# Decoder layer start-up: batch 2's transposed input staged in the third layer norm's buffer so that its first projection can run earlier

A Trainium2 kernel in raw Bass, reviewed for correctness before it was run.

## The reference

~~~python
import numpy as np
import jax
import jax.numpy as jnp
def _softmax(x, axis=-1):
    return jax.nn.softmax(x, axis=axis)
def _gelu(x):
    return jax.nn.gelu(x, approximate=True)
def _silu(x):
    return jax.nn.silu(x)
def _sigmoid(x):
    return jax.nn.sigmoid(x)
def _layernorm(x, axis=-1, eps=1e-05):
    m = jnp.mean(x, axis=axis, keepdims=True)
    v = jnp.var(x, axis=axis, keepdims=True)
    return (x - m) / jnp.sqrt(v + eps)
def _scatter_add(tgt, idx, src, axis=0):
    return tgt.at[idx].add(src)
def _segment_sum(src, seg, n):
    return jax.ops.segment_sum(src, seg, n)
kernel_name = 'mk_decoder_postln_d1_seqx_r4_d3e54d'
def setup_inputs(seed: int=0):
    np.random.seed(seed)
    _w = jnp.asarray
    def _rec_inputs():
        import jax
        import jax.numpy as jnp
        _rk = jax.random.key(seed)
        x = 0.0001212 + 1 * jax.random.normal(jax.random.fold_in(_rk, 1), (8, 256, 512), jnp.float32)
        _lenS = 256 - jax.random.randint(jax.random.fold_in(_rk, 7), (8,), 0, max(1, 256 // 4) + 1, jnp.int32)
        _lenS2 = 256 - jax.random.randint(jax.random.fold_in(_rk, 8), (8,), 0, max(1, 256 // 4) + 1, jnp.int32)
        _ctx_2048P = jax.random.normal(jax.random.fold_in(_rk, 11), (8, 16, 512), jnp.float32)
        _ctx_2048c = jax.random.dirichlet(jax.random.fold_in(_rk, 511), 0.3 * jnp.ones((16,), jnp.float32), (8, 256))
        _ctx_2048t = jnp.einsum('bsk,bkd->bsd', _ctx_2048c, _ctx_2048P)
        _ctx_2048t = _ctx_2048t * jax.lax.rsqrt(jnp.mean(jnp.square(_ctx_2048t)) + 1e-12) * 0.953939
        ctx_2048 = 0.000173663 + 1.0001 * (_ctx_2048t + 0.3 * jax.random.normal(jax.random.fold_in(_rk, 611), (8, 256, 512), jnp.float32))
        return (x, ctx_2048)
    x, ctx_2048 = _rec_inputs()
    def _L0_attn_setup():
        import jax, jax.numpy as jnp
        import numpy as np
        EPS = 1e-05
        def _linear_scan(a, b):
            def combine(c1, c2):
                a1, b1 = c1
                a2, b2 = c2
                return (a2 * a1, a2 * b1 + b2)
            _, h = jax.lax.associative_scan(combine, (a, b), axis=1)
            return h
        key = jax.random.key(seed)
        ks = jax.random.split(key, 6)
        B, S, D = (4, 1024, 512)
        scale = 1.0 / np.sqrt(D)
        x = jax.random.normal(ks[0], (B, S, D), dtype=jnp.float32)
        Wi = jax.random.normal(ks[1], (D, D), dtype=jnp.float32) * scale
        Wf = jax.random.normal(ks[2], (D, D), dtype=jnp.float32) * scale
        Wg = jax.random.normal(ks[3], (D, D), dtype=jnp.float32) * scale
        w_norm = jnp.ones((D,), dtype=jnp.float32)
        Wo = jax.random.normal(ks[4], (D, D), dtype=jnp.float32) * scale
        return {'x': x, 'Wi': Wi, 'Wf': Wf, 'Wg': Wg, 'w_norm': w_norm, 'Wo': Wo}
    _L0_attn_all = _L0_attn_setup()
    _L0_attn_in = {k: v for k, v in _L0_attn_all.items() if k in ('Wi', 'Wf', 'Wg', 'w_norm', 'Wo')}
    del _L0_attn_all
    def _L0_xattn_setup():
        import jax, jax.numpy as jnp
        import numpy as np
        B_DIM, T_DIM, C_DIM = (16, 256, 512)
        def _wkv(w, u, k, v):
            Bn, Tn, Cn = k.shape
            NEG_INF = jnp.float32(-1e+38)
            def step(carry, kv_t):
                p, q, o = carry
                kt, vt = kv_t
                no = jnp.maximum(o, u + kt)
                A = jnp.exp(o - no)
                E = jnp.exp(u + kt - no)
                y = (A * p + E * vt) / (A * q + E)
                no2 = jnp.maximum(w + o, kt)
                A2 = jnp.exp(w + o - no2)
                E2 = jnp.exp(kt - no2)
                return ((A2 * p + E2 * vt, A2 * q + E2, no2), y)
            init = (jnp.zeros((Bn, Cn), k.dtype), jnp.zeros((Bn, Cn), k.dtype), jnp.full((Bn, Cn), NEG_INF, k.dtype))
            kT = jnp.moveaxis(k, 1, 0)
            vT = jnp.moveaxis(v, 1, 0)
            _, yT = jax.lax.scan(step, init, (kT, vT))
            return jnp.moveaxis(yT, 0, 1)
        key = jax.random.key(seed)
        k1, k2, k3, k4 = jax.random.split(key, 4)
        w = -jnp.exp(jax.random.normal(k1, (C_DIM,), jnp.float32))
        u = jax.random.normal(k2, (C_DIM,), jnp.float32)
        k = jax.random.normal(k3, (B_DIM, T_DIM, C_DIM), jnp.float32)
        v = jax.random.normal(k4, (B_DIM, T_DIM, C_DIM), jnp.float32)
        return {'B': B_DIM, 'T': T_DIM, 'C': C_DIM, 'w': w, 'u': u, 'k': k, 'v': v}
    _L0_xattn_all = _L0_xattn_setup()
    _L0_xattn_in = {k: v for k, v in _L0_xattn_all.items() if k in ('w', 'u')}
    del _L0_xattn_all
    def _L0_ffn_setup():
        import jax, jax.numpy as jnp
        import numpy as np
        QMAX = 127.0
        EPS = 1e-08
        def _quant_dequant(v, axis):
            scale = jnp.max(jnp.abs(v), axis=axis, keepdims=True) / QMAX
            scale = jnp.maximum(scale, EPS)
            q = jnp.clip(jnp.round(v / scale), -QMAX, QMAX)
            return q * scale
        def _ste(v, axis):
            return v + jax.lax.stop_gradient(_quant_dequant(v, axis) - v)
        key = jax.random.key(seed)
        k1, k2, k3 = jax.random.split(key, 3)
        H, I = (512, 1408)
        x = jax.random.normal(k1, (4, 512, H), dtype=jnp.float32)
        w_gate_up = jax.random.normal(k2, (2 * I, H), dtype=jnp.float32) * H ** (-0.5)
        w_down = jax.random.normal(k3, (H, I), dtype=jnp.float32) * I ** (-0.5)
        return {'x': x, 'w_gate_up': w_gate_up, 'w_down': w_down}
    _L0_ffn_all = _L0_ffn_setup()
    _L0_ffn_in = {k: v for k, v in _L0_ffn_all.items() if k in ('w_gate_up', 'w_down')}
    del _L0_ffn_all
    return {'x': x, 'ctx_2048': ctx_2048, 'L0_attn_Wi': _L0_attn_in['Wi'], 'L0_attn_Wf': _L0_attn_in['Wf'], 'L0_attn_Wg': _L0_attn_in['Wg'], 'L0_attn_w_norm': _L0_attn_in['w_norm'], 'L0_attn_Wo': _L0_attn_in['Wo'], 'L0_xattn_w': _L0_xattn_in['w'], 'L0_xattn_u': _L0_xattn_in['u'], 'L0_ffn_w_gate_up': _L0_ffn_in['w_gate_up'], 'L0_ffn_w_down': _L0_ffn_in['w_down']}
def reference(x, ctx_2048, L0_attn_Wi, L0_attn_Wf, L0_attn_Wg, L0_attn_w_norm, L0_attn_Wo, L0_xattn_w, L0_xattn_u, L0_ffn_w_gate_up, L0_ffn_w_down):
    import jax
    import jax.numpy as jnp
    def _L0_attn_ref(x, Wi, Wf, Wg, w_norm, Wo):
        import jax, jax.numpy as jnp
        import numpy as np
        EPS = 1e-05
        def _linear_scan(a, b):
            def combine(c1, c2):
                a1, b1 = c1
                a2, b2 = c2
                return (a2 * a1, a2 * b1 + b2)
            _, h = jax.lax.associative_scan(combine, (a, b), axis=1)
            return h
        i = jnp.einsum('bsd,ed->bse', x, Wi)
        f = jnp.einsum('bsd,ed->bse', x, Wf)
        g = jnp.einsum('bsd,ed->bse', x, Wg)
        logf = jax.nn.log_sigmoid(f)
        a = jnp.exp(logf)
        b = jax.nn.silu(i) * (1.0 - a)
        h = _linear_scan(a, b)
        xg = h * (g * jax.nn.sigmoid(g))
        var = jnp.mean(jnp.square(xg), axis=-1, keepdims=True)
        y = xg * jax.lax.rsqrt(var + EPS) * w_norm
        return jnp.einsum('bse,de->bsd', y, Wo)
    def _L0_xattn_ref(B, T, C, w, u, k, v):
        import jax, jax.numpy as jnp
        import numpy as np
        B_DIM, T_DIM, C_DIM = (16, 256, 512)
        def _wkv(w, u, k, v):
            Bn, Tn, Cn = k.shape
            NEG_INF = jnp.float32(-1e+38)
            def step(carry, kv_t):
                p, q, o = carry
                kt, vt = kv_t
                no = jnp.maximum(o, u + kt)
                A = jnp.exp(o - no)
                E = jnp.exp(u + kt - no)
                y = (A * p + E * vt) / (A * q + E)
                no2 = jnp.maximum(w + o, kt)
                A2 = jnp.exp(w + o - no2)
                E2 = jnp.exp(kt - no2)
                return ((A2 * p + E2 * vt, A2 * q + E2, no2), y)
            init = (jnp.zeros((Bn, Cn), k.dtype), jnp.zeros((Bn, Cn), k.dtype), jnp.full((Bn, Cn), NEG_INF, k.dtype))
            kT = jnp.moveaxis(k, 1, 0)
            vT = jnp.moveaxis(v, 1, 0)
            _, yT = jax.lax.scan(step, init, (kT, vT))
            return jnp.moveaxis(yT, 0, 1)
        return _wkv(w, u, k, v)
    def _L0_ffn_ref(x, w_gate_up, w_down):
        import jax, jax.numpy as jnp
        import numpy as np
        QMAX = 127.0
        EPS = 1e-08
        def _quant_dequant(v, axis):
            scale = jnp.max(jnp.abs(v), axis=axis, keepdims=True) / QMAX
            scale = jnp.maximum(scale, EPS)
            q = jnp.clip(jnp.round(v / scale), -QMAX, QMAX)
            return q * scale
        def _ste(v, axis):
            return v + jax.lax.stop_gradient(_quant_dequant(v, axis) - v)
        I = w_down.shape[1]
        xq = _ste(x, axis=-1)
        w1q = _ste(w_gate_up, axis=-1)
        gate_up = jnp.einsum('bsh,oh->bso', xq, w1q)
        gate, up = (gate_up[..., :I], gate_up[..., I:])
        h = jax.nn.silu(gate) * up
        hq = _ste(h, axis=-1)
        w2q = _ste(w_down, axis=-1)
        return jnp.einsum('bsi,oi->bso', hq, w2q)
    x = _layernorm(x + _L0_attn_ref(x, L0_attn_Wi, L0_attn_Wf, L0_attn_Wg, L0_attn_w_norm, L0_attn_Wo), axis=-1)
    x = _layernorm(x + _L0_xattn_ref(8, 256, 512, L0_xattn_w, L0_xattn_u, x, ctx_2048), axis=-1)
    x = _layernorm(x + _L0_ffn_ref(x, L0_ffn_w_gate_up, L0_ffn_w_down), axis=-1)
    return x
_drawn_inputs = setup_inputs
def setup_inputs(seed=0):
    import zlib
    import numpy as np
    out = dict(_drawn_inputs(seed))
    spreads = {'L0_attn_w_norm': (1.0, 0.2)}
    factors = {}
    for name, (base, spread) in spreads.items():
        noise = np.random.default_rng([zlib.crc32(name.encode()), seed]).standard_normal(out[name].shape)
        drawn = base * np.exp(spread * noise) if base else spread * noise
        out[name] = jnp.asarray(drawn.astype(out[name].dtype))
    for name, factor in factors.items():
        out[name] = (out[name] * factor).astype(out[name].dtype)
    return out
~~~

## The kernel before

This version passed the check below.

Parts that the change does not touch are left out, as marked.

~~~python
import concourse.bass as bass
from concourse import mybir
from contextlib import ExitStack
F32 = mybir.dt.float32
F32R = mybir.dt.float32r
F16 = mybir.dt.float16
BF16 = mybir.dt.bfloat16
ALU = mybir.AluOpType
ACT = mybir.ActivationFunctionType
AX = mybir.AxisListType
P = 128
BATCHES, T, D, I = 8, 256, 512, 1408
DB = D // P
TB = T // P
IB = I // P
TILES = BATCHES * TB
EPS = 1e-5
QMAX = 127.0
QEPS = 1e-8
HALF = 1536.0
ROUND = float(3 * 2 ** 22 + 0x6600)
CHUNKS = [(0, 512), (512, 512), (1024, I - 1024)]
NC = len(CHUNKS)
PARTS = [(0, (IB + 1) // 2), ((IB + 1) // 2, IB // 2)]
UP_LOADS = 2 * IB // 2
LOADS = UP_LOADS + DB
RING = 3
ROWS = 2 * IB + DB
SPREADS = [(0, IB, 6), (IB, 2 * IB, UP_LOADS), (2 * IB, ROWS, LOADS)]
PROJ = 6
U_CAP, U_FREE = 72.0, 16.0
def decoder_layer(nc, xT, x, cT, wfT, wiT, wgT, w_norm, woT, w, u, w_gate_up, w_down, out,
                  scratch):
    ctx = ExitStack()
    with ctx:
        def sb(name, shape, dt=F32):
            return ctx.enter_context(nc.sbuf_tensor(name, shape, dt))
        def sem(name):
            return ctx.enter_context(nc.semaphore(name))
# ... lines 40 to 114 left out
        hqT = sb("hqT", [P, IB, P], BF16)
        z3 = sb("z3", [P, 2, D])
        stats3 = sb("stats3", [P, 6])
        mv3 = sb("mv3", [P, 2, 2])
# ... lines 119 to 121 left out
        shift3 = sb("shift3", [P, 2])
        y3 = z3
        proj_ps = ctx.enter_context(nc.psum_tensor("proj_ps", [P, 2, 512], F32))
        turn_ps = ctx.enter_context(nc.psum_tensor("turn_ps", [P, 1024], F32))
        slot_ps = ctx.enter_context(nc.psum_tensor("slot_ps", [P, 2, 1024], F32))
# ... lines 127 to 130 left out
        def slot_16(s, n):
            return slot_ps[:, s, 0:n // 2].bitcast(F16)
        def part_16(s, part):
            n = PARTS[part][1] * P
            return slot_ps[:, s, part * 512:part * 512 + n // 2].bitcast(F16)
        def scales_ps(k):
            first, end, _ = SPREADS[k]
            return slot_ps[0:end - first, 1, 512:512 + P]
        def blocks(t, h):
            return t[:, h * (DB // 2):(h + 1) * (DB // 2), :]
        def flat_half(t, h):
            return blocks(t, h).rearrange("p c t -> p (c t)")
        def low_halves(ap):
            return ap.bitcast(F16)[:, 0::2]
        def flat(t):
            return t[:, :, :].rearrange("p c t -> p (c t)")
        def load_rows_of(q):
            r = ring[:, q % RING, :]
            if q < UP_LOADS:
                return (r[:, 0:2 * D].rearrange("p (a d) -> p a d", a=2),
                        slice(2 * q, 2 * q + 2))
            return r.rearrange("p (a d) -> p a d", a=1), slice(UP_LOADS + q, UP_LOADS + q + 1)
        gate_buf = ring[:, 2, :]
        def hid_buf(par):
            return ring[:, par, :]
        OUT_PROJ = 3
        staging = {
            (0, 0): x2[:, 0], (0, 1): x2[:, 1],
            (1, 0): num[:, :, :].rearrange("p (t a) c -> p t (a c)", t=2),
            (1, 1): den[:, :, :].rearrange("p (t a) c -> p t (a c)", t=2),
            (2, 0): x1[:, :, :], (2, 1): z3[:, :, :],
            (OUT_PROJ, 0): x2[:, 0], (OUT_PROJ, 1): x2[:, 1],
        }
        halves = list(staging)
        identity_zeroed = sem("identity_zeroed")
        identity_ready = sem("identity_ready")
        consts_ready = sem("consts_ready")
        cols_loaded = sem("cols_loaded")
        half_loaded = {k: sem(f"half_loaded{k[0]}{k[1]}") for k in halves}
        half_high = sem("half_high")
        f_low = sem("f_low")
        ig_low = sem("ig_low")
        wo_low_ready = sem("wo_low_ready")
        biases_ready = sem("biases_ready")
# ... lines 175 to 186 left out
        scales_spread = [sem(f"scales_spread{k}") for k in range(len(SPREADS))]
        xT_loaded = sem("xT_loaded")
        x_loaded = sem("x_loaded")
        x_high_ready = sem("x_high_ready")
        x_low_ready = sem("x_low_ready")
        proj_done = sem("proj_done")
        proj_read = sem("proj_read")
        forget_ready = sem("forget_ready")
        inp_ready = sem("inp_ready")
        forget_cut = sem("forget_cut")
        h_ready = sem("h_ready")
        xg_ready = sem("xg_ready")
        xg_high_ready = sem("xg_high_ready")
# ... lines 200 to 257 left out
        down_done = sem("down_done")
        down_read = sem("down_read")
        z3_ready = sem("z3_ready")
        stats3_ready = sem("stats3_ready")
        mv3_ready = sem("mv3_ready")
        ve3_ready = sem("ve3_ready")
        rstd3_ready = sem("rstd3_ready")
        neg_mean3_ready = sem("neg_mean3_ready")
        shift3_ready = sem("shift3_ready")
        y3_ready = sem("y3_ready")
        out_stored = [sem(f"out_stored{par}") for par in range(2)]
        block = ctx.enter_context(nc.Block())
        @block.sync
        def _(sp):
            def load_xT(b):
                wait(sp, h_ready, b)
                sp.dma_start(forget[:, :, :], xT[b]).then_inc(xT_loaded, 16)
            def load_x(b):
                wait(sp, z1_ready, b * TB)
                sp.dma_start(x_sb[:, :, :], x[b]).then_inc(x_loaded, 16)
            def load_half(k):
                m, half = k
                if m == OUT_PROJ:
                    sp.wait_ge(f_low, half + 1)
                    sp.wait_ge(half_high, half + 1)
                sp.dma_start(staging[k], (wfT, wiT, wgT, woT)[m][:, 2 * half:2 * half + 2, :]
                             ).then_inc(half_loaded[k], 16)
            def load_c(b):
                wait(sp, ev_ready, 2 * b)
                wait(sp, first_ready, b)
                sp.dma_start(c_sb[:, :, :], cT[b]).then_inc(c_loaded, 16)
            def load_rows(q):
                wait(sp, rows_turned, q - RING + 1)
                if q < UP_LOADS:
                    sp.dma_start(ring[:, q % RING, 0:2 * D].rearrange("p (a d) -> p a d", a=2),
                                 w_gate_up[:, 2 * q:2 * q + 2, :]).then_inc(row_loaded[q % RING], 16)
                else:
                    sp.dma_start(ring[:, q % RING, :],
                                 w_down[:, q - UP_LOADS, :]).then_inc(row_loaded[q % RING], 16)
            def load_columns():
                sp.dma_start(w_norm_col[:, :], w_norm).then_inc(cols_loaded, 16)
                sp.dma_start(w_col[:, :], w).then_inc(cols_loaded, 16)
                sp.dma_start(u_col[:, :], u).then_inc(cols_loaded, 16)
            def store_scales(k):
                first, end, loads = SPREADS[k]
                if k < 2:
                    sp.wait_ge(scales_read, k + 1)
                    sp.dma_start(scratch[0, first * P:end * P].rearrange("(r p) -> r p", p=P),
                                 scale_out[0:end - first, k, :]).then_inc(scales_stored[k], 16)
                else:
                    sp.wait_ge(row_scale_ready, loads)
                    sp.dma_start(scratch[0, first * P:end * P].rearrange("(r p) -> p r", p=P),
                                 row_scale[:, first:end],
                                 allow_slow_non_contiguous=True).then_inc(scales_stored[k], 16)
            def spread_scales(k):
                first, end, _ = SPREADS[k]
                sp.wait_ge(scales_stored[k], 16)
                sp.dma_start(scale_rows[:, first * P:end * P],
                             scratch[0:1, first * P:end * P].to_broadcast(
                                 [P, (end - first) * P])).then_inc(scales_spread[k], 16)
            def store(n, b, par):
                sp.wait_ge(y3_ready, n + 1)
                sp.dma_start(out[b, par], y3[:, par, :]).then_inc(out_stored[par], 16)
            def iteration(b):
                load_xT(b + 2)
                load_c(b + 1)
                store(b * TB - 2, b - 1, 0)
# ... lines 325 to 327 left out
            load_half((0, 0))
            load_xT(0)
            load_columns()
            load_half((0, 1))
# ... lines 332 to 334 left out
            load_rows(2)
            load_half((2, 0))
            load_half((2, 1))
            load_rows(3)
            load_x(0)
            load_rows(4)
            load_half((OUT_PROJ, 0))
            load_rows(5)
            load_half((OUT_PROJ, 1))
            load_xT(1)
            for q in range(6, 8):
                load_rows(q)
            store_scales(0)
            load_rows(8)
            load_c(0)
            for q in range(9, 13):
                load_rows(q)
            spread_scales(0)
            load_x(1)
            store_scales(1)
            load_c(1)
            load_xT(2)
            for q in range(13, 15):
                load_rows(q)
            store_scales(2)
            spread_scales(1)
            spread_scales(2)
            load_x(2)
            with sp.Fori(1, BATCHES - 2) as b:
                iteration(b)
            load_c(7)
            store(10, 5, 0)
            store(11, 5, 1)
            store(12, 6, 0)
            store(13, 6, 1)
            store(14, 7, 0)
            store(15, 7, 1)
            for par in range(2):
                sp.wait_ge(out_stored[par], 16 * BATCHES)
        @block.tensor
        def _(pe):
            def product(out, pairs):
                terms = [(a, b) for a, _, b, _ in pairs]
                terms += [(al, b) for _, al, b, _ in pairs]
                terms += [(a, bl) for a, _, _, bl in pairs]
                for i, (a, b) in enumerate(terms):
                    last = nc.tensor.matmul(out, a, b, start=(i == 0), stop=(i == len(terms) - 1))
                return last
            def project(b, k):
                m, half = k // 2, k % 2
                if k == 0:
                    pe.wait_ge(x_high_ready, b + 1)
                    pe.wait_ge(x_low_ready, b + 1)
                if isinstance(b, int) and b == 0:
                    pe.wait_ge(half_high, 2 * m + 2)
                    if m == 0:
                        pe.wait_ge(f_low, 2)
                    else:
                        pe.wait_ge(ig_low, 2 * m)
                if k < 2:
                    wait(pe, z1_ready, b * TB - TB + k + 1)
                else:
                    pe.wait_ge(proj_read, b * PROJ + k - 1)
                for j in range(2):
                    e = slice((half * 2 + j) * P, (half * 2 + j + 1) * P)
                    last = product(proj_ps[:, k % 2, j * T:(j + 1) * T],
                                   [(proj_high[:, m, d, e], proj_low[:, m, d, e],
                                     x_high[:, d, :], x_low[:, d, :]) for d in range(DB)])
                last.then_inc(proj_done, 1)
            def sum_squares(b):
                pe.wait_ge(sq_sum_ready, b + 1)
                if isinstance(b, int) and b == 0:
                    pe.wait_ge(consts_ready, 1)
                wait(pe, z2_ready, 2 * b)
                for t in range(TB):
                    last = nc.tensor.matmul(sumsq_ps[:, t:t + 1], sq[:, 0, t * P:(t + 1) * P],
                                            ones[:, 0:1], start=True, stop=True)
                last.then_inc(sumsq_done, 1)
            def project_out(b, t):
                if isinstance(b, int) and b == 0:
                    pe.wait_ge(half_high, 2 * OUT_PROJ + 2)
                    pe.wait_ge(wo_low_ready, 2)
                pe.wait_ge(xg_high_ready, b + 1)
                pe.wait_ge(xg_low_ready, b + 1)
                pe.wait_ge(proj_read, b * PROJ + 5 + t)
                tok = slice(t * P, (t + 1) * P)
                product(proj_ps[:, t, :],
                        [(xg_high[:, e, tok], xg_low[:, e, tok], wo_high[:, e, :],
                          wo_low[:, e, :]) for e in range(DB)]).then_inc(wo_done, 1)
            def turn_keys(b, h):
                pe.wait_ge(x1_ready, b * TB + TB)
                pe.wait_ge(msq_ready, b + 1)
                wait(pe, xq_ready, b)
                for t in range(TB):
                    for c in range(2 * h, 2 * h + 2):
                        last = nc.tensor.transpose(turn_feat[:, c, t * P:(t + 1) * P],
                                                   x1[:, t, c * P:(c + 1) * P], identity[:, :])
                last.then_inc(k_turned, 1)
            def turn_values(b, h):
                pe.wait_ge(y_ready, 2 * b + 2)
# ... lines 435 to 450 left out
            def mlp_up(b, par, t, chunks=range(NC)):
                n = b * TB + t
                for c in chunks:
                    at, width = CHUNKS[c]
                    s = (t + c) % 2
                    if isinstance(n, int) and n == 1 and c < 2:
                        pe.wait_ge(mlp_read, c + 2)
                    if c == 0:
                        if t == 0:
                            pe.wait_ge(xq_ready, b + 1)
                        if isinstance(n, int) and n == 0:
                            pe.wait_ge(rows_kept, LOADS)
                        wait(pe, hq_ready, 2 * n - 2)
                    elif c == 1:
                        wait(pe, down_read, n - 1)
                    else:
                        pe.wait_ge(mlp_read, n * NC + 1)
                    for half in range(2):
# ... lines 469 to 475 left out
            def chunks_read(n):
                return (min(n + 2, TILES) if isinstance(n, int) else n + 2) * NC
            def turn_hidden(n, t, part):
                s = (t + 1 + NC) % 2
                if isinstance(n, int) and n == TILES - 1:
                    pe.wait_ge(down_read, n)
                pe.wait_ge(hid_rounded, 2 * n + part + 1)
# ... lines 483 to 523 left out
            def warm_up():
                for _ in range(24):
                    nc.tensor.transpose(proj_ps[:, 0, 0:P // 2].bitcast(F16), identity16[:, :],
                                        identity16[:, :])
            def keep_busy(count, spare=slot_ps[:, 0, 512:512 + P // 2]):
                for _ in range(count):
                    nc.tensor.transpose(spare.bitcast(F16), identity16[:, :], identity16[:, :])
            def iteration(b, par):
# ... lines 532 to 536 left out
                mlp_up(b, par, 0, [2])
                project(b + 2, 0)
                project(b + 2, 1)
                project(b + 2, 2)
                turn_hidden(n - 1, 1, 0)
                turn_hidden(n - 1, 1, 1)
                project(b + 2, 3)
                mlp_down(n - 1, 1)
                mlp_up(b, par, 1, [0])
                project(b + 2, 4)
                project(b + 2, 5)
                mlp_up(b, par, 1, [1])
                mlp_up(b, par, 1, [2])
# ... lines 550 to 561 left out
            warm_up()
            project(0, 0)
            project(0, 1)
            turn_rows(1)
            project(0, 2)
            turn_rows(2)
            project(0, 3)
            project(0, 4)
            project(0, 5)
            for q in range(3, 6):
                turn_rows(q)
            turn_scales(0)
            keep_busy(28)
            pe.wait_ge(xg_ready, 1)
            keep_busy(28)
            project_out(0, 0)
            sum_squares(0)
            project_out(0, 1)
            turn_rows(6)
            turn_rows(7)
            keep_busy(16)
            project(1, 0)
            turn_rows(8)
            turn_keys(0, 0)
            turn_keys(0, 1)
            project(1, 1)
            keep_busy(24)
            turn_rows(9)
            project(1, 2)
            project(1, 3)
            project(1, 4)
            project(1, 5)
            keep_busy(28)
            pe.wait_ge(inp_ready, 2)
            keep_busy(40)
            pe.wait_ge(h_ready, 2)
            keep_busy(36)
            turn_scales(1)
            turn_values(0, 0)
            for q in range(10, 12):
                turn_rows(q)
            turn_values(0, 1)
            project_out(1, 0)
            sum_squares(1)
            turn_rows(12)
            project_out(1, 1)
            project(2, 0)
            for q in range(13, 15):
                turn_rows(q)
            project(2, 1)
            turn_inputs(0)
            project(2, 2)
            turn_keys(1, 0)
            mlp_up(0, 0, 0, [0])
            turn_keys(1, 1)
            mlp_up(0, 0, 0, [1])
            project(2, 3)
            mlp_up(0, 0, 0, [2])
            project(2, 4)
            project(2, 5)
            pe.wait_ge(proj_read, 2 * PROJ + 5)
            keep_busy(28, proj_ps[:, 0, 0:P // 2])
            pe.wait_ge(num_ready, 4)
            keep_busy(36, proj_ps[:, 0, 0:P // 2])
            pe.wait_ge(h_ready, 3)
            keep_busy(28, proj_ps[:, 0, 0:P // 2])
            turn_values(1, 0)
            turn_values(1, 1)
# ... lines 630 to 666 left out
            mlp_up(7, 1, 1, [0])
            mlp_up(7, 1, 1, [1])
            mlp_up(7, 1, 1, [2])
            turn_hidden(14, 0, 0)
            turn_hidden(14, 0, 1)
            mlp_down(14, 0)
            turn_hidden(15, 1, 0)
            turn_hidden(15, 1, 1)
            mlp_down(15, 1)
        @block.scalar
        def _(act):
            def read_projection(b, k):
                m = k // 2
                e = slice(k % 2 * 2, k % 2 * 2 + 2)
                act.wait_ge(proj_done, b * PROJ + k + 1)
                if m == 1:
                    wait(act, x1_ready, b * TB)
                if m == 2:
                    wait(act, sumsq_done, b)
                src = proj_ps[:, k % 2, :].rearrange("p (e t) -> p e t", e=2)
                dst = (forget, inp, gate)[m]
                if m == 0:
                    nc.scalar.activation(dst[:, e, :], src, ACT.Tanh, bias=zero_bias[:, :],
                                         scale=0.5).then_inc(proj_read, 1)
                else:
                    nc.scalar.activation(dst[:, e, :], src, ACT.Silu,
                                         bias=zero_bias[:, :]).then_inc(proj_read, 1)
            def forget_gate(b):
                act.wait_ge(proj_read, b * PROJ + 2)
                nc.scalar.activation(forget[:, :, :], forget[:, :, :], ACT.Identity,
                                     bias=gate_bias[:, :], scale=0.5).then_inc(forget_ready, 1)
            def split_x(b):
                act.wait_ge(xT_loaded, b * 16 + 16)
                wait(act, proj_done, b * PROJ)
                nc.scalar.activation(x_high[:, :, :], forget[:, :, :], ACT.Identity,
                                     bias=zero_bias[:, :]).then_inc(x_high_ready, 1)
            def split_states(b):
                act.wait_ge(xg_ready, b + 1)
                wait(act, wo_done, b * TB)
                nc.scalar.activation(xg_high[:, :, :], inp[:, :, :], ACT.Identity,
                                     bias=zero_bias[:, :]).then_inc(xg_high_ready, 1)
            def split_half(k):
                m, half = k
                act.wait_ge(half_loaded[k], 16)
                if m == OUT_PROJ:
                    act.wait_ge(cols_loaded, 48)
                    for j in range(2):
                        e = 2 * half + j
                        last = nc.scalar.activation(wo_high[:, e, :], staging[k][:, j, :],
                                                    ACT.Identity, bias=zero_bias[:, :],
                                                    scale=w_norm_col[:, e:e + 1])
                else:
                    last = nc.scalar.activation(proj_high[:, m, 2 * half:2 * half + 2, :],
                                                staging[k], ACT.Identity, bias=zero_bias[:, :])
                last.then_inc(half_high, 1)
            def square(b):
                act.wait_ge(xg_ready, b + 1)
                nc.scalar.activation(sq[:, :, :], inp[:, :, :], ACT.Square,
                                     bias=zero_bias[:, :]).then_inc(sq_ready, 1)
            def exponential(b, h):
                act.wait_ge(k_turned, 2 * b + h + 1)
                wait(act, xq_turned, b)
                if isinstance(b, int) and b == 0:
                    act.wait_ge(biases_ready, 2)
                    act.wait_ge(ig_low, 4)
                for c in range(2 * h, 2 * h + 2):
                    last = nc.scalar.activation(num[:, c, :], turn_feat[:, c, :], ACT.Exp,
# ... lines 734 to 749 left out
            def normalise_1(b):
                act.wait_ge(shift1_ready, b + 1)
                wait(act, k_turned, 2 * b)
                wait(act, z2_ready, 2 * b)
                if isinstance(b, int) and b == 0:
                    act.wait_ge(ig_low, 4)
                for t in range(TB):
                    nc.scalar.activation(x1[:, t, :], z1[:, t, :], ACT.Identity,
                                         bias=shift1[:, t:t + 1],
                                         scale=rstd1[:, t:t + 1]).then_inc(x1_ready, 1)
            def normalise_3(n, t):
                act.wait_ge(shift3_ready, n + 1)
                nc.scalar.activation(y3[:, t, :], z3[:, t, :], ACT.Identity,
                                     bias=shift3[:, t:t + 1],
                                     scale=rstd3[:, t:t + 1]).then_inc(y3_ready, 1)
# ... lines 765 to 788 left out
            def read_hidden(n, t, part):
# ... lines 790 to 792 left out
                nc.scalar.activation(
                    hqT[:, first:first + count, :].rearrange("p i t -> p (i t)"),
                    part_16((t + 1 + NC) % 2, part), ACT.Identity,
                    bias=half_bias[:, :]).then_inc(hq_ready, 1)
            def keep_rows(q):
                act.wait_ge(rows_turned, q + 1)
                if q < UP_LOADS:
# ... lines 800 to 868 left out
            split_half((0, 0))
            split_x(0)
            split_half((0, 1))
            split_half((1, 0))
            split_half((1, 1))
            silu_tables()
            read_projection(0, 0)
            split_half((2, 0))
            read_projection(0, 1)
            keep_rows(0)
            forget_gate(0)
            split_half((2, 1))
            keep_rows(1)
            read_projection(0, 2)
            read_projection(0, 3)
            split_half((OUT_PROJ, 0))
            keep_rows(2)
            split_half((OUT_PROJ, 1))
            read_projection(0, 4)
            read_projection(0, 5)
            keep_rows(3)
            read_scales(0)
            split_states(0)
            square(0)
            split_x(1)
            keep_rows(4)
            exp_tables()
            decay()
            for q in range(5, 7):
                keep_rows(q)
            silu_tables()
            normalise_1(0)
            read_projection(1, 0)
            exp_tables()
            exponential(0, 0)
            exponential(0, 1)
            keep_rows(7)
            silu_tables()
            read_projection(1, 1)
            keep_rows(8)
            read_projection(1, 2)
            forget_gate(1)
            read_projection(1, 3)
            exp_tables()
            logarithm(0, 0)
            logarithm(0, 1)
            reciprocal(0, 0)
            reciprocal(0, 1)
            silu_tables()
            read_projection(1, 4)
            read_projection(1, 5)
            keep_rows(9)
            read_scales(1)
            split_states(1)
            square(1)
            keep_rows(10)
            split_x(2)
            for q in range(11, 13):
                keep_rows(q)
            read_projection(2, 0)
            keep_rows(13)
            round_2(0, 0, 0)
            round_2(0, 0, 1)
            keep_rows(14)
            read_projection(2, 1)
            read_inputs(0, 0)
            normalise_1(1)
            exp_tables()
            exponential(1, 0)
            exponential(1, 1)
            forget_gate(2)
            silu_tables()
            read_projection(2, 2)
            read_projection(2, 3)
            silu(0, 0, 0, [0])
            exp_tables()
# ... lines 945 to 948 left out
            silu_tables()
            read_projection(2, 4)
            read_projection(2, 5)
            silu(0, 0, 0, [1])
            split_states(2)
# ... lines 954 to 1008 left out
            silu(7, 1, 1, [0])
            silu(7, 1, 1, [1])
            round_hidden(14, 0, 1)
            silu(7, 1, 1, [2])
            read_hidden(14, 0, 0)
            read_hidden(14, 0, 1)
            normalise_3(13, 1)
            round_hidden(15, 1, 0)
            round_hidden(15, 1, 1)
            read_hidden(15, 1, 0)
            read_hidden(15, 1, 1)
        @block.gpsimd
        def _(pool):
            def split_x(b):
                pool.wait_ge(x_high_ready, b + 1)
                nc.gpsimd.tensor_tensor(x_low[:, :, :], forget[:, :, :],
                                        x_high[:, :, :].bitcast(F32),
                                        ALU.subtract).then_inc(x_low_ready, 1)
            def round_rows(q):
                pool.wait_ge(row_inv_ready, q + 1)
                rows, cols = load_rows_of(q)
                for a in range(cols.stop - cols.start):
                    c = cols.start + a
                    last = nc.gpsimd.tensor_scalar(rows[:, a, :], rows[:, a, :],
                                                   row_inv[:, c:c + 1], ROUND, ALU.mult, ALU.add)
                last.then_inc(rows_rounded, 1)
            def sum_blocks(b):
                pool.wait_ge(sq_ready, b + 1)
                nc.gpsimd.tensor_tensor(sq[:, 0:2, :], sq[:, 0:2, :], sq[:, 2:4, :],
                                        ALU.add).then_inc(sq_pair_ready, 1)
                pool.wait_ge(sq_pair_ready, b + 1)
# ... lines 1040 to 1115 left out
            def iteration(b, par):
                n = b * TB
                split_x(b + 2)
                residual_3(n - 2, 1 - par, 0)
                hidden(b, 0, [0])
# ... lines 1121 to 1156 left out
            round_rows(0)
            split_x(0)
            for q in range(1, 6):
                round_rows(q)
            sum_blocks(0)
            split_x(1)
            round_rows(6)
            rms_scale(0)
            round_rows(7)
            rstd_1(0)
            round_rows(8)
            past_values(0, 0)
            past_values(0, 1)
            round_rows(9)
            round_rows(10)
            first_token(0)
            round_rows(11)
            newton(0, 0)
            newton(0, 1)
            round_rows(12)
            sum_blocks(1)
            split_x(2)
            rms_scale(1)
            round_rows(13)
            rstd_2(0)
            round_rows(14)
            rstd_1(1)
            past_values(1, 0)
            past_values(1, 1)
            hidden(0, 0, [0])
            first_token(1)
            newton(1, 0)
            newton(1, 1)
            hidden(0, 0, [1])
            hidden(0, 0, [2])
            sum_blocks(2)
            rstd_2(1)
# ... lines 1194 to 1231 left out
        def _(dve):
            def split_half(k):
                m, half = k
                dve.wait_ge(half_high, 2 * m + half + 1)
                d = slice(2 * half, 2 * half + 2)
                if m == OUT_PROJ:
# ... lines 1238 to 1248 left out
            def weigh_inputs(b):
                dve.wait_ge(forget_ready, b + 1)
                dve.wait_ge(proj_read, b * PROJ + 4)
                nc.vector.scalar_tensor_tensor(flat(inp), flat(forget), 1.0, flat(inp),
                                               ALU.subtract, ALU.mult).then_inc(inp_ready, 1)
            def recurrence(b):
                dve.wait_ge(inp_ready, b + 1)
                nc.vector.memset(forget[:, :, 0:1], 0.0).then_inc(forget_cut, 1)
                dve.wait_ge(forget_cut, b + 1)
                nc.vector.tensor_tensor_scan(flat(inp), flat(forget), flat(inp), 0.0, ALU.mult,
                                             ALU.subtract).then_inc(h_ready, 1)
            def gating(b):
                dve.wait_ge(h_ready, b + 1)
                dve.wait_ge(proj_read, b * PROJ + 6)
                nc.vector.tensor_tensor(flat(inp), flat(inp), flat(gate),
                                        ALU.mult).then_inc(xg_ready, 1)
# ... lines 1265 to 1367 left out
            def scale_products(b, t, chunks=range(NC)):
                n = b * TB + t
                for c in chunks:
                    at, width = CHUNKS[c]
                    dve.wait_ge(mlp_done, n * NC + c + 1)
                    if c == 0:
                        if isinstance(n, int) and n == 0:
                            dve.wait_ge(scales_spread[0], 16)
                            dve.wait_ge(scales_spread[1], 16)
# ... lines 1377 to 1405 left out
                dve.wait_ge(hid_top_ready, n + 1)
                wait(dve, down_read, n - 1)
                nc.vector.tensor_scalar(hid_scale[:, t:t + 1], hid_top[:, :],
                                        x2_scale[:, par, t:t + 1], QEPS,
                                        ALU.mult, ALU.max).then_inc(hid_scale_ready, 1)
                dve.wait_ge(hid_scale_ready, n + 1)
                nc.vector.reciprocal(hid_rec[:, :], hid_scale[:, t:t + 1]).then_inc(hid_rec_ready, 1)
                dve.wait_ge(hid_rec_ready, n + 1)
                wait(dve, hid_rounded, 2 * n - 2)
                nc.vector.tensor_scalar(hid_inv[:, t:t + 1], hid_rec[:, :],
                                        x2_scale[:, par, t:t + 1], QMAX,
                                        ALU.mult, ALU.mult).then_inc(hid_inv_ready, 1)
            def read_down(n, b, t):
                if isinstance(n, int) and n == 0:
                    dve.wait_ge(scales_spread[2], 16)
                dve.wait_ge(down_done, n + 1)
                wait(dve, out_stored[t], b * 16)
                s = (t + NC) % 2
                nc.vector.scalar_tensor_tensor(z3[:, t, :], slot_ps[:, s, 0:D],
                                               hid_scale[:, t:t + 1], scale_rows[:, 2 * I:],
                                               ALU.mult, ALU.mult).then_inc(down_read, 1)
            def layer_norm_3(n, t):
                dve.wait_ge(z3_ready, n + 1)
                wait(dve, shift3_ready, n - 1)
                nc.vector.bn_stats(stats3[:, :], z3[:, t, :]).then_inc(stats3_ready, 1)
                wait_apart(dve, stats3_ready, n + 1)
                nc.vector.bn_aggr(mv3[:, t, :], stats3[:, :]).then_inc(mv3_ready, 1)
            def residual_last(n, t):
                dve.wait_ge(down_read, n + 1)
                nc.vector.tensor_tensor(z3[:, t, :], z3[:, t, :], x2[:, 1, t, :],
                                        ALU.add).then_inc(z3_ready, 1)
            def layer_norm_last(n, t):
                dve.wait_ge(z3_ready, n + 1)
                nc.vector.bn_stats(stats3[:, :], z3[:, t, :]).then_inc(stats3_ready, 1)
                wait_apart(dve, stats3_ready, n + 1)
                dve.wait_ge(shift3_ready, TILES - 2)
# ... lines 1442 to 1445 left out
            def normalise_last(n, t):
                dve.wait_ge(rstd3_ready, n + 1)
                dve.wait_ge(y3_ready, n)
                nc.vector.tensor_scalar(y3[:, t, :], z3[:, t, :], mv3[:, t, 0:1],
                                        rstd3[:, t:t + 1], ALU.subtract,
                                        ALU.mult).then_inc(y3_ready, 1)
# ... lines 1452 to 1664 left out
def kernel(**inputs):
# ... lines 1666 to 1696 left out
    args = [nc.dram_tensor(f"{name}_dram", a.shape, mybir.dt.from_np(a.dtype),
                           kind="ExternalInput").ap() for name, a in arrays.items()]
    out = nc.dram_tensor("out_dram", (BATCHES, TB, P, D), F32, kind="ExternalOutput").ap()
    scratch = nc.dram_tensor("scratch_dram", (1, ROWS * P), F32, kind="Internal").ap()
# ... lines 1701 to 1704 left out
~~~

## The change

In the prologue, batch 2's transposed input had to wait for `forget`, which batch 1's recurrence holds. The change loads that one input into the still idle `z3`, through `x_home`, so its load, its high/low split and `project(2, 0)` move ahead of batch 1's output projection. New waits cover the changed use of the buffers and of the projection bank: staging reads before the load, `h_ready` before `forget` is overwritten, `proj_read` around bank 0, and the split counters before `z3` is first written by `read_down`. Real matrix work thereby replaces two idle-filling `keep_busy` runs on the tensor engine.

~~~diff
--- before.py
+++ after.py
@@ -149,8 +149,11 @@
             if q < UP_LOADS:
                 return (r[:, 0:2 * D].rearrange("p (a d) -> p a d", a=2),
                         slice(2 * q, 2 * q + 2))
             return r.rearrange("p (a d) -> p a d", a=1), slice(UP_LOADS + q, UP_LOADS + q + 1)
+        third_x = z3[:, :, :].rearrange("p a (b c) -> p (a b) c", c=T)
+        def x_home(b):
+            return third_x if isinstance(b, int) and b == 2 else forget[:, :, :]
         gate_buf = ring[:, 2, :]
         def hid_buf(par):
             return ring[:, par, :]
         OUT_PROJ = 3
@@ -269,10 +272,14 @@
         block = ctx.enter_context(nc.Block())
         @block.sync
         def _(sp):
             def load_xT(b):
-                wait(sp, h_ready, b)
-                sp.dma_start(forget[:, :, :], xT[b]).then_inc(xT_loaded, 16)
+                if isinstance(b, int) and b == 2:
+                    sp.wait_ge(half_high, 6)
+                    sp.wait_ge(ig_low, 4)
+                else:
+                    wait(sp, h_ready, b)
+                sp.dma_start(x_home(b), xT[b]).then_inc(xT_loaded, 16)
             def load_x(b):
                 wait(sp, z1_ready, b * TB)
                 sp.dma_start(x_sb[:, :, :], x[b]).then_inc(x_loaded, 16)
             def load_half(k):
@@ -346,15 +353,15 @@
                 load_rows(q)
             store_scales(0)
             load_rows(8)
             load_c(0)
+            load_xT(2)
             for q in range(9, 13):
                 load_rows(q)
             spread_scales(0)
             load_x(1)
             store_scales(1)
             load_c(1)
-            load_xT(2)
             for q in range(13, 15):
                 load_rows(q)
             store_scales(2)
             spread_scales(1)
@@ -390,9 +397,11 @@
                     if m == 0:
                         pe.wait_ge(f_low, 2)
                     else:
                         pe.wait_ge(ig_low, 2 * m)
-                if k < 2:
+                if k == 0 and isinstance(b, int) and b == 2:
+                    pe.wait_ge(proj_read, PROJ + 5)
+                elif k < 2:
                     wait(pe, z1_ready, b * TB - TB + k + 1)
                 else:
                     pe.wait_ge(proj_read, b * PROJ + k - 1)
                 for j in range(2):
@@ -415,9 +424,12 @@
                     pe.wait_ge(half_high, 2 * OUT_PROJ + 2)
                     pe.wait_ge(wo_low_ready, 2)
                 pe.wait_ge(xg_high_ready, b + 1)
                 pe.wait_ge(xg_low_ready, b + 1)
-                pe.wait_ge(proj_read, b * PROJ + 5 + t)
+                if isinstance(b, int) and b == 1 and t == 0:
+                    pe.wait_ge(proj_read, 2 * PROJ + 1)
+                else:
+                    pe.wait_ge(proj_read, b * PROJ + 5 + t)
                 tok = slice(t * P, (t + 1) * P)
                 product(proj_ps[:, t, :],
                         [(xg_high[:, e, tok], xg_low[:, e, tok], wo_high[:, e, :],
                           wo_low[:, e, :]) for e in range(DB)]).then_inc(wo_done, 1)
@@ -591,22 +603,18 @@
             project(1, 3)
             project(1, 4)
             project(1, 5)
             keep_busy(28)
-            pe.wait_ge(inp_ready, 2)
-            keep_busy(40)
-            pe.wait_ge(h_ready, 2)
-            keep_busy(36)
             turn_scales(1)
+            project(2, 0)
             turn_values(0, 0)
             for q in range(10, 12):
                 turn_rows(q)
             turn_values(0, 1)
             project_out(1, 0)
             sum_squares(1)
             turn_rows(12)
             project_out(1, 1)
-            project(2, 0)
             for q in range(13, 15):
                 turn_rows(q)
             project(2, 1)
             turn_inputs(0)
@@ -678,8 +686,10 @@
             def read_projection(b, k):
                 m = k // 2
                 e = slice(k % 2 * 2, k % 2 * 2 + 2)
                 act.wait_ge(proj_done, b * PROJ + k + 1)
+                if isinstance(b, int) and b == 2 and k == 0:
+                    act.wait_ge(h_ready, 2)
                 if m == 1:
                     wait(act, x1_ready, b * TB)
                 if m == 2:
                     wait(act, sumsq_done, b)
@@ -697,9 +707,9 @@
                                      bias=gate_bias[:, :], scale=0.5).then_inc(forget_ready, 1)
             def split_x(b):
                 act.wait_ge(xT_loaded, b * 16 + 16)
                 wait(act, proj_done, b * PROJ)
-                nc.scalar.activation(x_high[:, :, :], forget[:, :, :], ACT.Identity,
+                nc.scalar.activation(x_high[:, :, :], x_home(b), ACT.Identity,
                                      bias=zero_bias[:, :]).then_inc(x_high_ready, 1)
             def split_states(b):
                 act.wait_ge(xg_ready, b + 1)
                 wait(act, wo_done, b * TB)
@@ -916,17 +926,16 @@
             reciprocal(0, 1)
             silu_tables()
             read_projection(1, 4)
             read_projection(1, 5)
+            split_x(2)
             keep_rows(9)
             read_scales(1)
             split_states(1)
             square(1)
-            keep_rows(10)
-            split_x(2)
-            for q in range(11, 13):
+            read_projection(2, 0)
+            for q in range(10, 13):
                 keep_rows(q)
-            read_projection(2, 0)
             keep_rows(13)
             round_2(0, 0, 0)
             round_2(0, 0, 1)
             keep_rows(14)
@@ -1020,9 +1029,9 @@
         @block.gpsimd
         def _(pool):
             def split_x(b):
                 pool.wait_ge(x_high_ready, b + 1)
-                nc.gpsimd.tensor_tensor(x_low[:, :, :], forget[:, :, :],
+                nc.gpsimd.tensor_tensor(x_low[:, :, :], x_home(b),
                                         x_high[:, :, :].bitcast(F32),
                                         ALU.subtract).then_inc(x_low_ready, 1)
             def round_rows(q):
                 pool.wait_ge(row_inv_ready, q + 1)
@@ -1172,11 +1181,11 @@
             first_token(0)
             round_rows(11)
             newton(0, 0)
             newton(0, 1)
+            split_x(2)
             round_rows(12)
             sum_blocks(1)
-            split_x(2)
             rms_scale(1)
             round_rows(13)
             rstd_2(0)
             round_rows(14)
@@ -1417,8 +1426,10 @@
                                         ALU.mult, ALU.mult).then_inc(hid_inv_ready, 1)
             def read_down(n, b, t):
                 if isinstance(n, int) and n == 0:
                     dve.wait_ge(scales_spread[2], 16)
+                    dve.wait_ge(x_high_ready, 3)
+                    dve.wait_ge(x_low_ready, 3)
                 dve.wait_ge(down_done, n + 1)
                 wait(dve, out_stored[t], b * 16)
                 s = (t + NC) % 2
                 nc.vector.scalar_tensor_tensor(z3[:, t, :], slot_ps[:, s, 0:D],
~~~

## The check

The check is the build for the chip, then a run in the instruction-level simulator with its race detector on. The run must end, and the outputs must be finite and agree with the reference within bounds. The ways it can end:

A. it passes
B. a data race: two accesses to the same memory (SBUF, PSUM or DRAM) that nothing orders, a PSUM bank conflict among them
C. a semaphore race: a wait that different increments can meet, or an increment or clear that is not ordered with a wait and can change what the wait sees
D. deadlock or hang: instructions wait on each other for ever, whether the build finds the cycle, the simulator stops, or the run times out
E. NaN or inf turns up in an output or on the way
F. wrong values: finite, but they differ from the reference by more than the check allows
G. a read of memory that was never written or still holds another tile's data, or an access out of bounds
H. the build refuses the kernel: no space, an operand or instruction that the hardware rules do not allow, or a check of the builder such as low-precision accumulation
I. the chip stops the program with an error

## The review, before the run

**xT_loaded (least trusted).** All `load_xT` calls add 16 to one semaphore, and ACT's `split_x(b)` waits for `b * 16 + 16`. Before the change each load waited for `h_ready >= b`. The previous input had then been split, projected and scanned, so one load at most was in flight.

`load_xT(2)` now waits only for `half_high >= 6` and `ig_low >= 4`. Both belong to weight splitting and say nothing about `xT[1]`.

The SP waits between `load_xT(1)` and `load_xT(2)` are:
- `load_rows(6)`, `(7)` and `(8)`: `rows_turned` of 4, 5 and 6. The sixth is `turn_rows(5)`. Pool's `round_rows(5)` precedes its `split_x(1)`, and PE runs `turn_rows(5)` before `turn_scales(0)`.
- `store_scales(0)`: `scales_read >= 1`. ACT runs `read_scales(0)` before `split_x(1)`.
- `load_c(0)`: thresholds of zero.

None follows ACT's wait for 32. The first that would is `load_rows(9)`: it needs `turn_rows(6)`, hence `round_rows(6)`, which Pool runs after `split_x(1)`. The new load stands just ahead of it.

Nor does timing separate the loads. PE reaches its `xg_ready` wait with rows 0 to 5 turned, so once `h_ready` reaches 1 SP can issue the whole run with little or no stalling. Two 512 KiB loads are then in flight on one semaphore. ACT's wait for 32 can count increments of `xT[2]` while part of `xT[1]` is missing from `forget`. The Trainium skill's DMA page describes this hazard and advises one semaphore per in-flight slot. Elsewhere the kernel obeys that, with `row_loaded[q % RING]` and a `half_loaded` per half. `cols_loaded` is shared, but its visible wait is for the full 48.

**z3.** Its earlier use is staging half (2, 1). ACT's reads end by `half_high` 6, and the low-half reads by `ig_low` 4. The next writer, `read_down(0)`, waits for `x_high_ready` and `x_low_ready` of 3. The view `p a (b c) -> p (a b) c` is [128, 4, 256], matching `forget`. Safe.

**forget.** Batch 2's first tanh waits for `h_ready` 2, and ACT has already passed `split_states(1)`, which needs `xg_ready` 2. The second half follows in ACT order. Loop trips use `forget`, since `x_home` tests for an int. Safe.

**x_high, x_low.** ACT waits for `proj_done` 12, after `project(1, 5)`. Pool follows through `x_high_ready` 3. Safe.

**proj_ps bank 0.** `project(2, 0)` waits for `proj_read` 11, that is `read_projection(1, 4)`. `project_out(1, 0)` waits for 13, which is `read_projection(2, 0)`. `project(2, 2)` waits only for 13, but PE passed `z1_ready` 4 in `project(2, 1)`, so the residual has read the bank. Safe.

**Bank 1.** `project_out(1, 1)` waits for 12 and `project(2, 1)` for `z1_ready` 4. Safe.

**Deadlock.** `project(2, 0)` needs both splits. ACT's follows `read_projection(1, 5)`. Pool's follows `round_rows(11)` and `newton(0, 1)`. Load 11 needs nine turned rows, and PE turns row 9 before `project(1, 2)`. `read_projection(2, 0)` needs nothing from `keep_rows(10)`. No cycle found.

**Removed PE waits.** `inp_ready` and `h_ready` guarded idle filler. `turn_values` keeps its own `y_ready` wait, and the loop shows no such waits before it. Safe as far as the visible code shows.

**Counts.** `proj_done`, `proj_read`, `x_high_ready` and `x_low_ready` keep their order and totals.

**Numerics and build.** The values and arithmetic are the same, and the new views are ordinary contiguous ones.

The missing order between the two `xT` loads and the wait for 32 is the one suspicion that no line closes.

Chances: A 0.25, B 0.05, C 0.61, D 0.03, E 0.01, F 0.02, G 0.01, H 0.01, I 0.01

Forecast: C.

## The result

The version failed with a semaphore race.

~~~text
SemaphoreRace: SP (I-91) increments semaphore 136:xT_loaded from 32 to 48 and is not ordered after Activation (I-2845)'s wait for it >= 32, which can be met by SP (I-79) (incremented it to 32) and also by this update: on hardware the wait may pass after either.
~~~

## The repair

A later version passed the same check. Against the failing version:

~~~diff
--- before.py
+++ after.py
@@ -183,18 +183,19 @@
         scales_turned = sem("scales_turned")
         scales_read = sem("scales_read")
         row_inv_ready = sem("row_inv_ready")
         rows_rounded = sem("rows_rounded")
         rows_turned = sem("rows_turned")
         rows_kept = sem("rows_kept")
         scales_stored = [sem(f"scales_stored{k}") for k in range(len(SPREADS))]
         scales_spread = [sem(f"scales_spread{k}") for k in range(len(SPREADS))]
         xT_loaded = sem("xT_loaded")
+        third_loaded = sem("third_loaded")
         x_loaded = sem("x_loaded")
         x_high_ready = sem("x_high_ready")
         x_low_ready = sem("x_low_ready")
         proj_done = sem("proj_done")
         proj_read = sem("proj_read")
         forget_ready = sem("forget_ready")
         inp_ready = sem("inp_ready")
         forget_cut = sem("forget_cut")
         h_ready = sem("h_ready")
@@ -263,28 +264,32 @@
         z3_ready = sem("z3_ready")
         stats3_ready = sem("stats3_ready")
         mv3_ready = sem("mv3_ready")
         ve3_ready = sem("ve3_ready")
         rstd3_ready = sem("rstd3_ready")
         neg_mean3_ready = sem("neg_mean3_ready")
         shift3_ready = sem("shift3_ready")
         y3_ready = sem("y3_ready")
         out_stored = [sem(f"out_stored{par}") for par in range(2)]
+        def x_landed(b):
+            if isinstance(b, int) and b == 2:
+                return third_loaded, 16
+            return xT_loaded, b * 16 + 16 if isinstance(b, int) and b < 2 else b * 16
         block = ctx.enter_context(nc.Block())
         @block.sync
         def _(sp):
             def load_xT(b):
                 if isinstance(b, int) and b == 2:
                     sp.wait_ge(half_high, 6)
                     sp.wait_ge(ig_low, 4)
                 else:
                     wait(sp, h_ready, b)
-                sp.dma_start(x_home(b), xT[b]).then_inc(xT_loaded, 16)
+                sp.dma_start(x_home(b), xT[b]).then_inc(x_landed(b)[0], 16)
             def load_x(b):
                 wait(sp, z1_ready, b * TB)
                 sp.dma_start(x_sb[:, :, :], x[b]).then_inc(x_loaded, 16)
             def load_half(k):
                 m, half = k
                 if m == OUT_PROJ:
                     sp.wait_ge(f_low, half + 1)
                     sp.wait_ge(half_high, half + 1)
                 sp.dma_start(staging[k], (wfT, wiT, wgT, woT)[m][:, 2 * half:2 * half + 2, :]
@@ -700,19 +705,19 @@
                                          scale=0.5).then_inc(proj_read, 1)
                 else:
                     nc.scalar.activation(dst[:, e, :], src, ACT.Silu,
                                          bias=zero_bias[:, :]).then_inc(proj_read, 1)
             def forget_gate(b):
                 act.wait_ge(proj_read, b * PROJ + 2)
                 nc.scalar.activation(forget[:, :, :], forget[:, :, :], ACT.Identity,
                                      bias=gate_bias[:, :], scale=0.5).then_inc(forget_ready, 1)
             def split_x(b):
-                act.wait_ge(xT_loaded, b * 16 + 16)
+                act.wait_ge(*x_landed(b))
                 wait(act, proj_done, b * PROJ)
                 nc.scalar.activation(x_high[:, :, :], x_home(b), ACT.Identity,
                                      bias=zero_bias[:, :]).then_inc(x_high_ready, 1)
             def split_states(b):
                 act.wait_ge(xg_ready, b + 1)
                 wait(act, wo_done, b * TB)
                 nc.scalar.activation(xg_high[:, :, :], inp[:, :, :], ACT.Identity,
                                      bias=zero_bias[:, :]).then_inc(xg_high_ready, 1)
             def split_half(k):
~~~

## Which parts matter

Each of these was run through the same check:

- only the part of the repair at lines 192 to 192 (from `x_loaded = sem("x_loaded")`) of the failing version: failed with a semaphore race, as before
- the repair without its part at lines 281 to 281 (from `sp.dma_start(x_home(b), xT[b]).then_inc(xT_loaded, 16)`) of the failing version: failed with a semaphore race, as before
- the repair without its part at lines 709 to 709 (from `act.wait_ge(xT_loaded, b * 16 + 16)`) of the failing version: deadlocked ("DeadlockException: Deadlock detected! / simulate(): machine quiescent with 15 timeline(s) still parked — deadlock: /   core 0 I-105: parked on SemWait { wait: SyncWait { sync_type: semaphore, id: 125, ant_name: Some("scales_read"), wait_mode: sem_ge_imm, wait_value: Some(2), wait_reg: None }, receive_overhead_ns: 0 }")

## Why

**The fault.** `load_xT` adds 16 to `xT_loaded` for every batch, and ACT's `split_x(b)` waits with `act.wait_ge(xT_loaded, b * 16 + 16)`. Batch 1's wait is therefore for 32. Loads 0, 1 and 2 bring the count to 16, 32 and 48. In the message, I-79 is `load_xT(1)`, I-91 is `load_xT(2)`, and I-2845 is the wait in `split_x(1)`.

Before the change, SP held `load_xT(2)` at `wait(sp, h_ready, b)` with b = 2. The second recurrence needs `forget_ready` 2, and ACT issues `forget_gate(1)` after `split_x(1)`. The wait for 32 was thus over before the third load could start.

The change replaced that guard with `sp.wait_ge(half_high, 6)` and `sp.wait_ge(ig_low, 4)`, which follow weight splitting. It also moved the call up to just after `load_c(0)`. The waits left on SP between the two loads do not supply the order:

- `load_rows(6)` to `load_rows(8)` need at most `rows_turned` 6, and Pool rounds row 5 before its `split_x(1)`.
- `store_scales(0)` needs `scales_read` 1, which ACT raises in `read_scales(0)`, ahead of `split_x(1)`.

So the step from 32 to 48 has no order against the wait. A count of 32 can hold increments from either load, as the tool says.

**What the repair does.** It gives the third load a semaphore of its own, `third_loaded`. Exactly one DMA raises it by 16, and ACT waits for 16. The wait for 32 can then be met only by loads 0 and 1. The next load on `xT_loaded` is batch 3's, in the loop, behind `h_ready` 3. Since that semaphore now misses one load, `x_landed` lowers later thresholds to `b * 16`: batch 3 waits for 48, and the total after batch 7 is 7 × 16 = 112. This is a cure: the ambiguous count is gone.

**Which lines matter.**

- Declaring the semaphore alone left the race.
- Without the new `then_inc`, the third load still raises `xT_loaded`, and the race stayed.
- Without the new `act.wait_ge`, the run deadlocked. ACT would wait in `split_x(2)` for 48, while loads 0 and 1 give 32. The next 16 come from `load_xT(3)` in SP's loop. SP stands earlier, at `store_scales(1)`, the only visible wait for `scales_read` at 2. ACT raises that in `read_scales(1)`, after `split_x(2)`. Each waits for the other.

So the producer and the consumer had to move together. `x_landed` serves both; its `b * 16` branch was not tested apart. The `z3` staging, the `proj_read` waits and the `read_down` waits were left as they were, and the repaired version passed.

**Not settled.** Either half of the SP edit alone, the weaker guard or the earlier place, would probably have kept the order, but with the rest of the change each looks set to deadlock. At the old place SP first waits in `store_scales(1)` for `read_scales(1)`, which ACT now runs after `split_x(2)`. At the new place with `h_ready` 2, SP does not reach `load_rows(9)`, while PE turns row 9 before `project(1, 2)`. Neither was run. Moving `load_xT(2)` just below `load_rows(9)` looks sufficient for the order, since that load needs row 6, rounded after Pool's `split_x(1)`. That was not run, and `turn_rows` is not printed. No run shows whether any byte was actually wrong.

## On a chip

Harm is possible. The Trainium skill's page "DMA: Bandwidth & Descriptors" says that the engines of a DMA each add to the count and finish independently, and that two loads in flight on one semaphore were seen to release a reader over stale data on trn2, so `split_x(1)` could split a partly loaded `forget` and spoil batch 1. How often these two loads would overlap that closely is not shown.

## The review in hindsight

The review was right in letter and cause. The deciding step was to list each SP wait between the two loads and ask whether it follows ACT's wait: "None follows ACT's wait for 32. The first that would is `load_rows(9)`". The tool named the same pair of loads and the same wait.

One supporting sentence goes too far: "once `h_ready` reaches 1 SP can issue the whole run with little or no stalling". Program order on PE does not show that rows 0 to 5 are turned by then, and `store_scales(0)` still needs ACT's `read_scales(0)`. The verdict did not need that timing claim, because the missing order is enough for the checker.

## What to carry to other kernels

When a load is moved earlier and its guard replaced, check what else the old guard ordered. Here it protected the buffer and also kept the shared semaphore's next increment behind the earlier wait. A new buffer does not free the load from the old count: list the issuing engine's waits between the two loads and see whether any follows the earlier consumer's wait. If none does, give the load its own semaphore, and change its increment, its wait and the later thresholds together; moving the increment without the wait deadlocked here.
